# A change to a kernel

A Trainium2 kernel in Tile. Each change is traced through the code before it is run; then its result is given, and at the end why.

## The inputs

The reference program's inputs, by name, type and shape:

~~~text
L0_attn_a_x: float32 [2, 1024, 512]
L0_attn_a_w_in: float32 [2560, 512]
L0_attn_a_w_out: float32 [512, 512]
L0_attn_b_Wq1: float32 [512, 512]
L0_attn_b_Wq2: float32 [512, 512]
L0_attn_b_Wk: float32 [512, 512]
L0_attn_b_Wv: float32 [512, 512]
L0_attn_b_Wlam: float32 [512, 16]
L0_attn_b_Wo: float32 [512, 512]
L0_ffn_w_gate_up: float32 [4096, 512]
L0_ffn_w_proj: float32 [512, 2048]
~~~

## The kernel

This version passes the check below. Parts that the changes do not touch are left out, as marked.

~~~python
import math
from contextlib import ExitStack
import concourse.bass as bass
import concourse.tile as tile
from concourse import mybir
from concourse.bass import ts
from concourse.masks import make_identity
from concourse._compat import with_exitstack
F32 = mybir.dt.float32
F32R = mybir.dt.float32r
BF = mybir.dt.bfloat16
AF = mybir.ActivationFunctionType
ALU = mybir.AluOpType
AX = mybir.AxisListType
P = 128
D = 512
NKC = D // P
NT = 2048
NTT = NT // P
SEQ = 1024
BLK = 512
TPB = BLK // P
NBLK = NT // BLK
HD = 32
CHUNK = 64
CPB = BLK // CHUNK
FF = 2048
NF = FF // P
LN_EPS = 1e-5
RMS_EPS = 1.1920928955078125e-07
A_MIN, A_MAX = 0.6, 0.9995
PREFIX_MIN = 1e-6
TERNARY_CUT = 0.501953125
SCALE_MIN = 1e-8
MASKED = -1e30
# ... lines 36 to 51 left out
):
    nc = tc.nc
    const = ctx.enter_context(tc.tile_pool(name="const", bufs=1))
    xpool = ctx.enter_context(tc.tile_pool(name="xres", bufs=1))
    ps_pools = []
    def open_psum(s, name):
        ps_pools.append((
            s.enter_context(tc.tile_pool(name=f"ps_big_{name}", bufs=2, space=bass.MemoryType.PSUM)),
            s.enter_context(tc.tile_pool(name=f"ps_bank_{name}", bufs=4, space=bass.MemoryType.PSUM)),
        ))
    def big(name):
        return ps_pools[-1][0].tile([P, 2, BLK], F32, tag="big", name=name)
    def bank(name):
        return ps_pools[-1][1].tile([P, BLK], F32, tag="bank", name=name)
    xres = [xpool.tile([P, D], F32, tag=f"x{i}", name=f"x{i}") for i in range(NTT)]
    def load_x(lo, hi):
        for i in range(lo, hi):
            nc.sync.dma_start(out=xres[i], in_=x[ts(i, P), :])
    load_x(0, TPB)
    ident = const.tile([P, P], F32, name="ident")
    make_identity(nc, ident)
    ident16 = const.tile([P, P], BF, name="ident16")
    make_identity(nc, ident16)
    groupmean = const.tile([P, P], BF, name="groupmean")
# ... lines 76 to 78 left out
    ffmean = const.tile([P, 1], F32, name="ffmean")
    nc.vector.memset(ffmean, 1.0 / FF)
    two = const.tile([P, 1], F32, name="two")
    nc.vector.memset(two, 2.0)
    ln_eps = const.tile([P, 1], F32, name="ln_eps")
    nc.vector.memset(ln_eps, LN_EPS)
    rms_eps = const.tile([P, 1], F32, name="rms_eps")
    nc.vector.memset(rms_eps, RMS_EPS)
    def layernorm_stats(pool, tiles, name):
        n = len(tiles)
        mv = pool.tile([P, n, 2], F32, tag="ln_mv", name=f"mv_{name}")
        for j, i in enumerate(tiles):
            st = pool.tile([P, 6], F32, tag="ln_st", name=f"st_{name}_{j}")
            nc.vector.bn_stats(st, xres[i])
            nc.vector.bn_aggr(mv[:, j, :], st)
        rstd = pool.tile([P, n], F32, tag="ln_rstd", name=f"rstd_{name}")
        nc.scalar.activation(rstd, mv[:, :, 1], AF.Sqrt, bias=ln_eps)
        nc.vector.reciprocal(rstd, rstd)
        return mv, rstd
    def normal_transposed(pool, i, j, mv, rstd, name, psum=bank):
        xn = pool.tile([P, D], F32, tag="xn", name=f"xn_{name}")
        nc.vector.tensor_scalar(
            xn, xres[i], mv[:, j, 0:1], rstd[:, j : j + 1], ALU.subtract, ALU.mult
        )
        pt = psum(f"xnt_{name}")
        for c in range(NKC):
            nc.tensor.transpose(pt[:, ts(c, P)], xn[:, ts(c, P)], ident)
        return pt.rearrange("p (c t) -> p c t", c=NKC)
    with ExitStack() as s:
        open_psum(s, "a")
        wa = s.enter_context(tc.tile_pool(name="wa", bufs=1))
        ap_ = s.enter_context(tc.tile_pool(name="a_act", bufs=2))
        w_sec = []
        for i in range(5):
            w = wa.tile([P, NKC, D], F32, tag=f"w_in{i}", name=f"w_in{i}")
# ... lines 114 to 119 left out
        w_out = wa.tile([P, NKC, D], F32, name="w_out")
        nc.sync.dma_start(out=w_out, in_=w_out_t.rearrange("(c p) n -> p c n", p=P))
        load_x(2 * TPB, NTT)
        headmean = wa.tile([P, NKC, 16], F32, name="headmean")
        nc.gpsimd.memset(headmean, 1.0 / HD)
        for base, sign in ((0, 1), (HD - 1, -1)):
# ... lines 126 to 129 left out
        headrow = wa.tile([16, NKC, P], F32, name="headrow")
        nc.gpsimd.memset(headrow, 1.0)
        for base, sign in ((0, 1), (HD - 1, -1)):
# ... lines 133 to 136 left out
        goes_on = wa.tile([P, BLK], F32, name="goes_on")
# ... lines 138 to 140 left out
        for i in range(2):
            z = wa.tile([P, BLK], F32, name=f"a_start{i}")
            nc.gpsimd.memset(z, 0.0)
            a_start.append(z)
        def a_input(t):
            tiles = range(t * TPB, (t + 1) * TPB)
            mv, rstd = layernorm_stats(ap_, tiles, f"a{t}")
            xt = ap_.tile([P, NKC, BLK], F32, tag="xt", name=f"a_xt{t}")
            for j, i in enumerate(tiles):
                pt = normal_transposed(ap_, i, j, mv, rstd, f"a{i}")
                nc.scalar.copy(xt[:, :, ts(j, P)], pt)
            return xt
        def project(po, w, c, xt):
            for k in range(NKC):
                nc.tensor.matmul(
                    po, w[:, k, ts(c, P)], xt[:, k, :], start=(k == 0), stop=(k == NKC - 1)
                )
        before = [None] * NKC
        xt = a_input(0)
        for t in range(NBLK):
            q = ap_.tile([P, NKC, BLK], F32, tag="q", name=f"q{t}", bufs=1)
            pss = bank(f"pss{t}")
            for c in range(NKC):
# ... lines 164 to 166 left out
                sq = ap_.tile([P, BLK], F32, tag="sq", name=f"sq{t}_{c}")
# ... lines 168 to 171 left out
            rq = ap_.tile([16, BLK], F32, tag="rq", name=f"rq{t}")
            nc.scalar.activation(rq, pss[:16, :], AF.Sqrt, bias=rms_eps[:16])
            nc.vector.reciprocal(rq, rq)
            yt = ap_.tile([P, NKC, BLK], F32, tag="yt", name=f"yt{t}", bufs=1)
            for c in range(NKC):
# ... lines 177 to 182 left out
                u = ap_.tile([P, BLK], F32, tag="u", name=f"u{n}")
                nc.scalar.activation(u, kv[:, 0, :], AF.Tanh)
                v = ap_.tile([P, BLK], F32, tag="v", name=f"v{n}")
                nc.scalar.copy(v, kv[:, 1, :])
                a = ap_.tile([P, BLK], F32, tag="a", name=f"a{n}")
                nc.scalar.activation(a, ag[:, 0, :], AF.Sigmoid, bias=two)
                gate = ap_.tile([P, BLK], F32, tag="gate", name=f"gate{n}")
# ... lines 190 to 195 left out
                prefix = ap_.tile([P, BLK], F32, tag="prefix", name=f"prefix{n}")
                nc.vector.tensor_tensor_scan(prefix, a, start, 0.0, ALU.mult, ALU.add)
                inv = ap_.tile([P, BLK], F32, tag="inv", name=f"inv{n}")
# ... lines 199 to 201 left out
                acc = ap_.tile([P, BLK], F32, tag="acc", name=f"acc{n}")
                nc.vector.tensor_tensor_scan(acc, goes_on, u, 0.0, ALU.mult, ALU.add)
                state = ap_.tile([P, CPB + 1], F32, tag=f"state{c}", name=f"state{n}")
# ... lines 205 to 226 left out
                qn = ap_.tile([P, BLK], F32, tag="qn", name=f"qn{n}")
# ... lines 228 to 243 left out
    kept = ctx.enter_context(tc.tile_pool(name="kept", bufs=1, space=bass.MemoryType.DRAM))
    w_kept = [kept.tile([P, 3, D], F32R, tag=f"wk{f}", name=f"w_kept{f}") for f in range(NF)]
    def ternary(pool, dst, src, name):
        w32 = pool.tile([P, D], F32, tag="w32", name=f"w32_{name}", bufs=3)
        nc.sync.dma_start(out=w32, in_=src)
        w16 = pool.tile([P, D], BF, tag="w16", name=f"w16_{name}")
        nc.scalar.copy(w16, w32)
        mag = pool.tile([P, D], BF, tag="mag", name=f"mag_{name}")
        nc.scalar.activation(mag, w32, AF.Abs)
        sign = pool.tile([P, D], BF, tag="sign", name=f"sign_{name}")
# ... lines 254 to 256 left out
        scale = pool.tile([P, D], BF, tag="scale", name=f"scale_{name}")
        nc.vector.tensor_scalar(scale, pm, SCALE_MIN, None, ALU.max)
        q = pool.tile([P, D], BF, tag="q", name=f"q_{name}")
# ... lines 260 to 263 left out
        wq = pool.tile([P, D], BF, tag="wq", name=f"wq_{name}")
        nc.gpsimd.tensor_add(wq, q, w16)
        nc.scalar.copy(dst, wq)
    def ternary_chunk(pool, f, w):
        for e, src in enumerate((
            w_gu[f].rearrange("p c n -> p (c n)"),
            w_gu[NF + f].rearrange("p c n -> p (c n)"),
            w_pt[ts(f, P), :],
        )):
            ternary(pool, w[:, e, :], src, f"{'gud'[e]}{f}")
        nc.sync.dma_start(out=w_kept[f].bitcast(F32), in_=w.bitcast(F32))
    rings = []
    def ring(name):
        return rings[-1].tile([P, BLK], F32, tag="ring", name=name)
    def feed_forward(which, with_quant, store):
        with ExitStack() as s:
            wqp = s.enter_context(tc.tile_pool(name=f"wq{which}", bufs=1))
            ws = [wqp.tile([P, 3, D], F32R, tag=f"w{f}", name=f"w{which}_{f}") for f in range(NF)]
            fp = s.enter_context(tc.tile_pool(name=f"ff{which}", bufs=2))
            rings.append(
                s.enter_context(
                    tc.tile_pool(name=f"ff_ring{which}", bufs=4, space=bass.MemoryType.PSUM)
                )
            )
            ps_out = s.enter_context(
                tc.tile_pool(name=f"ff_out{which}", bufs=1, space=bass.MemoryType.PSUM)
            )
            def ff_input(t):
                tiles = range(t * TPB, (t + 1) * TPB)
                mv, rstd = layernorm_stats(fp, tiles, f"f{which}_{t}")
                xs = fp.tile([P, 2, NKC, BLK], F32R, tag="xs", name=f"xs{which}_{t}")
                for j, i in enumerate(tiles):
                    n = f"f{which}_{i}"
                    pt = normal_transposed(fp, i, j, mv, rstd, n, ring)
                    hi, lo = (xs[:, e, :, ts(j, P)] for e in range(2))
                    nc.scalar.copy(hi, pt)
                    nc.vector.tensor_sub(lo, pt, hi.bitcast(F32))
                return xs
            def gate_up(t, f, xs, ssq):
# ... lines 303 to 311 left out
                h = fp.tile([P, BLK], F32, tag="h", name=f"h{n}")
                nc.scalar.activation(h, pg, AF.Silu)
                nc.vector.tensor_mul(h, h, pu)
                hp = fp.tile([P, 2, BLK], F32R, tag="hs", name=f"hs{n}", bufs=3)
# ... lines 316 to 319 left out
                else:
                    sq = fp.tile([P, BLK], F32, tag="sq", name=f"sq{n}")
# ... lines 322 to 324 left out
            def down(f, hp, po):
                for j in range(TPB):
                    for e in range(2):
                        nc.tensor.matmul(
                            po[j], hp[:, e, ts(j, P)], ws[f][:, 2, :],
                            start=(f == 0 and e == 0), stop=(f == NF - 1 and e == 1),
                        )
            def finish_block(t, ssq, po):
# ... lines 333 to 337 left out
                inv = fp.tile([P, TPB], F32, tag="inv", name=f"inv{which}_{t}")
# ... lines 339 to 354 left out
            def down_one():
                t, f, hp, po, ssq = waiting.pop(0)
                down(f, hp, po)
                if f == NF - 1:
                    finish_block(t, ssq, po)
            for t in range(NBLK):
                ssq = fp.tile([P, BLK], F32, tag="ssq", name=f"ssq{which}_{t}")
                po = [
                    ps_out.tile([P, BLK], F32, tag=f"out{j}", name=f"f_out{which}_{t}_{j}")
# ... lines 364 to 379 left out
    NQ = SEQ // P
    NG = 4
    NH = 16
    QB = BLK // P
    HV = HD + 1
    with ExitStack() as s:
        b1 = s.enter_context(tc.tile_pool(name="b_one", bufs=1))
        b2 = s.enter_context(tc.tile_pool(name="b_two", bufs=2))
        ps_ring = s.enter_context(
            tc.tile_pool(name="b_ring", bufs=3, space=bass.MemoryType.PSUM)
        )
        ps_y = s.enter_context(tc.tile_pool(name="b_y", bufs=2, space=bass.MemoryType.PSUM))
        kd = s.enter_context(tc.tile_pool(name="b_dram", bufs=2, space=bass.MemoryType.DRAM))
        def banks(name, dtype=F32):
            return ps_ring.tile(
                [P, 2, BLK if dtype == F32 else 2 * BLK], dtype, tag="ring", name=name
            )
        causal = b1.tile([P, P], F32, name="causal")
# ... lines 398 to 402 left out
        ones = b1.tile([P, P], BF, name="ones")
        nc.gpsimd.memset(ones, 1.0)
        head_of = b1.tile([32 + NH, NKC, P], F32, name="head_of")
        nc.gpsimd.memset(head_of, 0.0)
        for base in (0, 32):
# ... lines 408 to 411 left out
        rows_of = [slice(0, NH), slice(32, 32 + NH)]
        maxima = []
        for i in range(4):
            m = b1.tile([P, QB, P], BF, name=f"maxima{i}")
            nc.gpsimd.memset(m, 0.0)
            maxima.append(m)
        w_l = b1.tile([P, NKC, NH], F32, name="w_l")
        nc.sync.dma_start(out=w_l, in_=wlam.rearrange("(c p) n -> p c n", p=P))
        val = b1.tile([P, NQ, NH, HV], F32, name="val")
        nc.gpsimd.memset(val[:, :, :, HD:HV], 1.0)
        pairs = [
# ... lines 423 to 425 left out
        xts, scratch, stacks, nmax, lams, totals, shares = {}, {}, {}, {}, {}, {}, {}
        def load_weights(b, g):
            w = b2.tile([P, NKC, D], F32, tag="w", name=f"w_qk{b}_{g}")
            src = wq1 if g < 2 else wq2
            nc.sync.dma_start(
                out=w[:, :, 0:256],
                in_=src[:, ts(g % 2, 256)].rearrange("(c p) n -> p c n", p=P),
            )
            nc.sync.dma_start(
                out=w[:, :, 256:384], in_=wk[:, ts(g, P)].rearrange("(c p) n -> p c n", p=P)
            )
            return w
        def normalise(b):
            tiles = range(b * NQ, (b + 1) * NQ)
            mv, rstd = layernorm_stats(b2, tiles, f"b{b}")
            xt = b1.tile([P, NKC, SEQ], F32, tag="xt", name=f"b_xt{b}")
            for j, i in enumerate(tiles):
                pt = normal_transposed(
                    b2, i, j, mv, rstd, f"b{i}", lambda n: banks(n)[:, 0, :]
                )
                nc.scalar.copy(xt[:, :, ts(j, P)], pt)
            xts[b] = xt
        def values(b, w_v):
            xt = xts[b]
            for j in range(NQ):
                pv = banks(f"pv{b}_{j}")[:, 0, :]
                for k in range(NKC):
                    nc.tensor.matmul(
                        pv, xt[:, k, ts(j, P)], w_v[:, k, :], start=(k == 0), stop=(k == NKC - 1)
                    )
                nc.vector.tensor_copy(
                    val[:, j, :, 0:HD], pv.rearrange("p (h d) -> p h d", d=HD)
                )
        def load_values(b):
            w_v = b2.tile([P, NKC, D], F32, tag="w", name=f"w_v{b}")
            nc.sync.dma_start(out=w_v, in_=wv.rearrange("(c p) n -> p c n", p=P))
            return w_v
        def lambdas(b):
            po = banks(f"pl{b}")
            for e in range(2):
                for k in range(NKC):
                    nc.tensor.matmul(
                        po[rows_of[1], e, :], w_l[:, k, :], xts[b][:, k, ts(e, BLK)],
                        start=(k == 0), stop=(k == NKC - 1),
                    )
            lam = b1.tile([32 + NH, SEQ], F32, tag="lam", name=f"lam{b}")
            nc.scalar.activation(
                lam[rows_of[1]], po[rows_of[1]].rearrange("p e n -> p (e n)"), AF.Sigmoid
            )
            lams[b] = lam
        def project(b, g, kind, w):
            n = f"{b}_{g}_{kind}"
            po = banks(f"pq{n}")
            for e in range(2):
                for k in range(NKC):
                    nc.tensor.matmul(
                        po[:, e, :], w[:, k, ts(kind, P)], xts[b][:, k, ts(e, BLK)],
                        start=(k == 0), stop=(k == NKC - 1),
                    )
            po = po.rearrange("p e n -> p (e n)")
            parts = b2.tile([P, 2, SEQ], F32R, tag="parts", name=f"parts{n}", bufs=1)
            hi, lo = parts[:, 0, :], parts[:, 1, :]
            if kind == 2:
                nc.scalar.copy(hi, po)
                nc.vector.tensor_sub(lo, po, hi.bitcast(F32))
            else:
                scale = 1.0 / math.sqrt(HD)
                nc.scalar.mul(hi, po, scale)
                nc.vector.scalar_tensor_tensor(
                    lo, po, scale, hi.bitcast(F32), ALU.mult, ALU.subtract
                )
            sc = kd.tile([4, 2, HD, SEQ], F32, tag=f"sc{kind}", name=f"sc{n}")
            for e in range(2):
                for i in range(4):
                    nc.sync.dma_start(
                        out=sc[i, e], in_=parts[ts(i, HD), e, :].bitcast(F32)
                    )
            scratch[b, g, kind] = sc
        def load_stack(b, g, kind, i):
            n = f"{b}_{g}_{kind}_{i}"
            sc = scratch[b, g, kind]
            if kind == 2:
                st = b2.tile([P, SEQ], F32R, tag="ks", name=f"ks{n}", bufs=4)
                for r in range(4):
                    nc.sync.dma_start(out=st[ts(r, HD)].bitcast(F32), in_=sc[i, r // 2])
            else:
                st = b2.tile([P, SEQ], F32R, tag="qs", name=f"qs{n}", bufs=6)
                for r in range(2):
                    nc.sync.dma_start(
                        out=st[ts(r, 2 * HD)].bitcast(F32),
                        in_=sc[i].rearrange("e d n -> (e d) n"),
                    )
            stacks[b, g, kind, i] = st
        def load_stacks(pair):
            b, g, p, par = pair
            for e in range(2):
                if par == 0:
                    load_stack(b, g, 2, 2 * p + e)
                load_stack(b, g, par, 2 * p + e)
        def operands(pair, e):
            b, g, p, par = pair
            i = 2 * p + e
            return stacks[b, g, 2, i], stacks[b, g, par, i], 4 * g + i
        def name(pair):
            return "_".join(map(str, pair))
        def maximum_unit(pair, u):
            if u == 0:
                nmax[pair] = b2.tile([P, NQ, 2], F32, tag="nmax", name=f"nmax{name(pair)}")
            jobs = [(j, None) for j in range(QB)]
            jobs += [(j, e) for j in range(QB, NQ) for e in range(2)]
            j, which = jobs[u]
            po = banks(f"s{name(pair)}_{u}")
            nk = (j + 1) * P
            for e in (0, 1) if which is None else (which,):
                ks, qs, _ = operands(pair, e)
                for lo in range(0, nk, BLK):
                    hi = min(nk, lo + BLK)
                    dst = po[:, e if which is None else lo // BLK, 0 : hi - lo]
                    nc.tensor.matmul(dst, qs[:, ts(j, P)], ks[:, lo:hi], start=True, stop=True)
            if which is None:
                diagonal = po[:, :, ts(j, P)]
                nc.vector.tensor_tensor(
                    diagonal, diagonal, causal.unsqueeze(1).to_broadcast([P, 2, P]), ALU.add
                )
                nc.vector.tensor_reduce(
                    nmax[pair][:, j, :], po[:, :, :nk], AX.X, ALU.max, negate=True
                )
            else:
                diagonal = po[:, 1, nk - BLK - P : nk - BLK]
                nc.vector.tensor_add(diagonal, diagonal, causal)
                nc.vector.tensor_reduce(
                    nmax[pair][:, j, which : which + 1],
                    po.rearrange("p e n -> p (e n)")[:, :nk], AX.X, ALU.max, negate=True,
                )
        turned = {}
        n_maxima = [0]
        def split_maxima(pair, half):
            m = maxima[n_maxima[0] % 4]
            n_maxima[0] += 1
            src = nmax[pair][:, ts(half, QB), :]
            part = m.rearrange("p j (e r) -> p j e r", r=HD)[:, :, 0:2, 0:3]
            rest = b2.tile([P, QB, 2], F32, tag="mrest", name=f"mrest{name(pair)}_{half}")
            nc.gpsimd.tensor_copy(part[:, :, :, 0], src)
            nc.gpsimd.tensor_sub(rest, src, part[:, :, :, 0])
            nc.gpsimd.tensor_copy(part[:, :, :, 1], rest)
            nc.gpsimd.tensor_sub(part[:, :, :, 2], rest, part[:, :, :, 1])
            turned[pair, half] = m
        def turn_maxima(pair, half):
            m = turned[pair, half]
            po = banks(f"mt{name(pair)}_{half}", BF)[:, 0, 0:BLK]
            for j in range(QB):
                nc.tensor.transpose(po[:, ts(j, P)], m[:, j, :], ident16)
            mt = b2.tile([P, BLK], BF, tag="mt", name=f"mt_s{name(pair)}_{half}", bufs=4)
            nc.vector.tensor_copy(mt, po)
            turned[pair, half] = mt
        units = [(qb, kb) for qb in range(2) for kb in range((qb + 1) * QB)]
        outs = {}
        def weights_unit(pair, u):
            qb, kb = units[u]
            lo = max(0, kb - qb * QB) * P
            nq = BLK - lo
            q0 = qb * BLK + lo
            po = banks(f"t{name(pair)}_{u}")
            diagonal = kb >= qb * QB
            for e in range(2):
                ks, qs, _ = operands(pair, e)
                nc.tensor.matmul(
                    po[:, e, :nq], ks[:, ts(kb, P)], qs[:, q0 : q0 + nq], start=True, stop=False
                )
            for e in range(2):
                parts = slice(HD * e, HD * e + 3)
                nc.tensor.matmul(
                    po[:, e, :nq], ones[parts], turned[pair, qb][parts, lo:],
                    start=False, stop=True,
                )
            pr = b2.tile([P, 2, BLK], F32, tag="pr", name=f"pr{name(pair)}_{u}", bufs=4)
            nc.scalar.activation(pr[:, :, :nq], po[:, :, :nq], AF.Exp)
            if diagonal:
                nc.gpsimd.affine_select(
                    out=pr[:, :, :P], in_=pr[:, :, :P], compare_op=ALU.is_ge, fill=0.0, base=0,
                    pattern=[[0, 2], [1, P]], channel_multiplier=-1,
                )
            return pr
        def weigh(pair, u, pr):
            b, g, p, par = pair
            qb, kb = units[u]
            lo = max(0, kb - qb * QB) * P
            if kb == 0:
                outs[pair] = ps_y.tile([P, BLK], F32, tag="y", name=f"y{name(pair)}_{qb}")
            y = outs[pair]
            last = kb == (qb + 1) * QB - 1
            for e in range(2):
                h = operands(pair, e)[2]
                nc.tensor.matmul(
                    y[64 * e : 64 * e + HV, lo:], val[:, kb, h, :], pr[:, e, : BLK - lo],
                    start=(kb == 0), stop=last,
                )
            if not last:
                return
            ys = b2.tile([P, BLK], F32, tag="ys", name=f"ys{name(pair)}_{qb}")
            c = g % 2
            if par == 0 and p == 0 and g % 2 == 0 and qb == 0:
                if g == 0:
                    totals[b] = b1.tile([32 + NH, SEQ], F32, tag="tot", name=f"tot{b}")
                    nc.gpsimd.memset(totals[b], 1.0)
                shares[b, g // 2] = b1.tile(
                    [P, NKC, SEQ], F32, tag=f"share{g // 2}", name=f"share{b}_{g // 2}"
                )
            for e in range(2):
                i = 2 * p + e
                rows = slice(64 * e, 64 * e + HV)
                nc.scalar.copy(ys[rows], y[rows])
                nc.sync.dma_start(
                    out=shares[b, g // 2][ts(i, HD), 2 * c + par, ts(qb, BLK)],
                    in_=ys[64 * e : 64 * e + HD],
                )
                h = 8 * c + 2 * i + par
                nc.sync.dma_start(
                    out=totals[b][32 * (g // 2) + h : 32 * (g // 2) + h + 1, ts(qb, BLK)],
                    in_=ys[64 * e + HD : 64 * e + HV],
                )
        def divide(b):
            for e in range(2):
                part = totals[b][:, ts(e, BLK)]
                nc.vector.reciprocal(part, part)
            part = totals[b][rows_of[1]]
            nc.vector.tensor_mul(part, part, lams[b][rows_of[1]])
        def combine(b, c, e):
            r = banks(f"r{b}_{c}_{e}")
            for half in range(2):
                nc.tensor.matmul(
                    r[:, half, :], head_of[rows_of[half], c, :],
                    totals[b][rows_of[half], ts(e, BLK)],
                    start=True, stop=True,
                )
            y1, y2 = (shares[b, half][:, c, ts(e, BLK)] for half in range(2))
            nc.vector.tensor_mul(y1, y1, r[:, 0, :])
            nc.vector.tensor_mul(y2, y2, r[:, 1, :])
            nc.gpsimd.tensor_sub(y1, y1, y2)
        def load_out(b):
            w_o = b2.tile([P, NKC, D], F32, tag="w", name=f"w_o{b}")
            nc.sync.dma_start(out=w_o, in_=wo.rearrange("(c p) n -> p c n", p=P))
            return w_o
        def project_out(b, j, w_o):
            po = banks(f"b_out{b}_{j}")[:, 0, :]
            for k in range(NKC):
                nc.tensor.matmul(
                    po, shares[b, 0][:, k, ts(j, P)], w_o[:, k, :],
                    start=(k == 0), stop=(k == NKC - 1),
                )
            xi = xres[b * NQ + j]
            nc.vector.tensor_add(xi, xi, po)
        def maxima_of(pair):
            for u in range(12):
                maximum_unit(pair, u)
                if u == 3:
                    split_maxima(pair, 0)
                if u == 11:
                    split_maxima(pair, 1)
        beside = {}
        def at(n, step, f, *args):
            beside.setdefault((n, step), []).append((f, args))
        held = {}
        def hold(key, f, *args):
            held[key] = f(*args)
        for n, pair in enumerate(pairs):
            b, g, p, par = pair
            following = pairs[n + 1] if n + 1 < len(pairs) else None
            if following:
                for u in range(12):
                    at(n, u, maximum_unit, following, u)
                at(n, 3, split_maxima, following, 0)
                at(n, 5, turn_maxima, following, 0)
                at(n, 11, split_maxima, following, 1)
                at(n + 1, 1, turn_maxima, following, 1)
            if n + 2 < len(pairs):
                at(n, 2, load_stacks, pairs[n + 2])
            nb, ng = divmod(4 * b + g + 1, NG)
            if p == 0 and nb < NT // SEQ:
                if par == 0:
                    at(n, 0, lambda nb=nb, ng=ng: hold(("w", nb, ng), load_weights, nb, ng))
                    for t, kind in ((5, 2), (9, 0)):
                        at(n, t, lambda nb=nb, ng=ng, k=kind: project(nb, ng, k, held["w", nb, ng]))
                else:
                    at(n, 5, lambda nb=nb, ng=ng: project(nb, ng, 1, held["w", nb, ng]))
            if g == 2 and p == 1 and par == 0 and b + 1 < NT // SEQ:
                at(n, 0, normalise, b + 1)
            if g == 3 and p == 1 and b + 1 < NT // SEQ:
                if par == 0:
                    at(n, 0, lambda b=b: hold(("v", b + 1), load_values, b + 1))
                else:
                    at(n + 1, 0, lambda b=b: values(b + 1, held["v", b + 1]))
                    at(n + 1, 1, lambda b=b: hold(("o", b), load_out, b))
                    at(n + 1, 2, lambda b=b: divide(b))
                    at(n + 1, 3, lambda b=b: lambdas(b + 1))
                    for c in range(NKC):
                        for e in range(2):
                            at(n + 1, 4 + 2 * c + e, combine, b, c, e)
                    for j in range(NQ):
                        at(n + 2, j, lambda b=b, j=j: project_out(b, j, held["o", b]))
        normalise(0)
        w0, wv0 = load_weights(0, 0), load_values(0)
        for kind in (2, 0, 1):
            project(0, 0, kind, w0)
# ... lines 730 to 733 left out
        maxima_of(pairs[0])
        turn_maxima(pairs[0], 0)
        turn_maxima(pairs[0], 1)
        waiting = []
        for n, pair in enumerate(pairs):
            for u in range(12):
                pr = weights_unit(pair, u)
                if n and u == 0 and pairs[n][0] != pairs[n - 1][0]:
                    while waiting:
                        weigh(*waiting.pop(0))
                for f, args in beside.get((n, u), ()):
                    f(*args)
                waiting.append((pair, u, pr))
                if len(waiting) > 3:
                    weigh(*waiting.pop(0))
                    weigh(*waiting.pop(0))
        while waiting:
            weigh(*waiting.pop(0))
# ... lines 752 to 759 left out
_INS = [
# ... lines 761 to 774 left out
):
# ... lines 776 to 780 left out
    def by_parity(w):
        w = _np.asarray(w).reshape(D, 2, 4, 2, HD)
        return w.transpose(0, 1, 3, 2, 4).reshape(D, D)
# ... lines 784 to 797 left out
    arrays, args = {}, []
    for name, a in zip(_INS, given):
        a = _np.ascontiguousarray(a)
        arrays[f"in_{name}_dram"] = a
        args.append(
            nc.dram_tensor(
# ... lines 804 to 806 left out
    args.append(nc.dram_tensor("out_dram", (NT, D), F32, kind="ExternalOutput").ap())
# ... lines 808 to 812 left out
~~~

## The check

Each version is built for the chip and then run in the instruction-level simulator with its race detector on. The run must end, and the outputs must be finite and agree with the reference within bounds. A version can fail by a data race, a semaphore race, a deadlock, NaN or inf, wrong values, a read of memory that it has not written, or a refusal by the build. The simulator fills memory that was never written with NaN and refuses most reads of bytes that still belong to an earlier tile. Tile gives a tile its slot at its first write; tiles of one tag take their slots in the order in which the code first writes them, while other ready work may be reordered; a deadlock over slots is found when the kernel is built. The race detector takes semaphore waits and drains, with what follows from them, as order. Queue order serves between TensorE's matmuls and transposes, except in the row-tile case below; on another engine it does not order a compute instruction's write after an earlier compute instruction's read, whatever the distance. It also counts as data races, when nothing orders them, two engines on one PSUM bank and 32-partition quadrant, reads included; two matmuls from different row tiles of one tiling mode into one bank and quadrant; and two Pool instructions in which different Q7 cores both read or both write the same 16 partitions, the cores being counted from each operand's start partition. A wait on an engine's compute instruction covers its earlier compute instructions. Most reads of SBUF or PSUM bytes last written under another tensor's name are refused, padding included.

## Change 1, to the kernel above

~~~diff
--- before.py
+++ after.py
@@ -386,13 +386,13 @@
         b1 = s.enter_context(tc.tile_pool(name="b_one", bufs=1))
         b2 = s.enter_context(tc.tile_pool(name="b_two", bufs=2))
         ps_ring = s.enter_context(
-            tc.tile_pool(name="b_ring", bufs=3, space=bass.MemoryType.PSUM)
+            tc.tile_pool(name="b_ring", bufs=7, space=bass.MemoryType.PSUM)
         )
-        ps_y = s.enter_context(tc.tile_pool(name="b_y", bufs=2, space=bass.MemoryType.PSUM))
+        ps_y = s.enter_context(tc.tile_pool(name="b_y", bufs=1, space=bass.MemoryType.PSUM))
         kd = s.enter_context(tc.tile_pool(name="b_dram", bufs=2, space=bass.MemoryType.DRAM))
-        def banks(name, dtype=F32):
+        def ring_bank(name, dtype=F32):
             return ps_ring.tile(
-                [P, 2, BLK if dtype == F32 else 2 * BLK], dtype, tag="ring", name=name
+                [P, BLK if dtype == F32 else 2 * BLK], dtype, tag="ring", name=name
             )
         causal = b1.tile([P, P], F32, name="causal")
         nc.gpsimd.memset(causal, 0.0)
@@ -417,13 +417,14 @@
             maxima.append(m)
         w_l = b1.tile([P, NKC, NH], F32, name="w_l")
         nc.sync.dma_start(out=w_l, in_=wlam.rearrange("(c p) n -> p c n", p=P))
-        val = b1.tile([P, NQ, NH, HV], F32, name="val")
+        val = b1.tile([P, NQ, NH + 1, HV], F32, name="val")
         nc.gpsimd.memset(val[:, :, :, HD:HV], 1.0)
+        nc.gpsimd.memset(val[:, :, NH, 0:HD], 0.0)
         pairs = [
             (b, g, p, par)
             for b in range(NT // SEQ) for g in range(NG) for p in range(2) for par in range(2)
         ]
-        xts, scratch, stacks, nmax, lams, totals, shares = {}, {}, {}, {}, {}, {}, {}
+        stats, xts, scratch, stacks, nmax, lams, totals, shares = {}, {}, {}, {}, {}, {}, {}, {}
         def load_weights(b, g):
             w = b2.tile([P, NKC, D], F32, tag="w", name=f"w_qk{b}_{g}")
             src = wq1 if g < 2 else wq2
@@ -435,55 +436,48 @@
                 out=w[:, :, 256:384], in_=wk[:, ts(g, P)].rearrange("(c p) n -> p c n", p=P)
             )
             return w
-        def normalise(b):
-            tiles = range(b * NQ, (b + 1) * NQ)
-            mv, rstd = layernorm_stats(b2, tiles, f"b{b}")
-            xt = b1.tile([P, NKC, SEQ], F32, tag="xt", name=f"b_xt{b}")
-            for j, i in enumerate(tiles):
-                pt = normal_transposed(
-                    b2, i, j, mv, rstd, f"b{i}", lambda n: banks(n)[:, 0, :]
-                )
-                nc.scalar.copy(xt[:, :, ts(j, P)], pt)
-            xts[b] = xt
+        def normal_stats(b):
+            stats[b] = layernorm_stats(b2, range(b * NQ, (b + 1) * NQ), f"b{b}")
+            xts[b] = b1.tile([P, NKC, SEQ], F32, tag="xt", name=f"b_xt{b}")
+        def normalise(b, j):
+            i = b * NQ + j
+            pt = normal_transposed(b2, i, j, *stats[b], f"b{i}", ring_bank)
+            nc.scalar.copy(xts[b][:, :, ts(j, P)], pt)
         def values(b, w_v):
             xt = xts[b]
             for j in range(NQ):
-                pv = banks(f"pv{b}_{j}")[:, 0, :]
+                pv = ring_bank(f"pv{b}_{j}")
                 for k in range(NKC):
                     nc.tensor.matmul(
                         pv, xt[:, k, ts(j, P)], w_v[:, k, :], start=(k == 0), stop=(k == NKC - 1)
                     )
                 nc.vector.tensor_copy(
-                    val[:, j, :, 0:HD], pv.rearrange("p (h d) -> p h d", d=HD)
+                    val[:, j, 0:NH, 0:HD], pv.rearrange("p (h d) -> p h d", d=HD)
                 )
         def load_values(b):
             w_v = b2.tile([P, NKC, D], F32, tag="w", name=f"w_v{b}")
             nc.sync.dma_start(out=w_v, in_=wv.rearrange("(c p) n -> p c n", p=P))
             return w_v
         def lambdas(b):
-            po = banks(f"pl{b}")
+            lam = b1.tile([32 + NH, SEQ], F32, tag="lam", name=f"lam{b}")
             for e in range(2):
+                po = ring_bank(f"pl{b}_{e}")
                 for k in range(NKC):
                     nc.tensor.matmul(
-                        po[rows_of[1], e, :], w_l[:, k, :], xts[b][:, k, ts(e, BLK)],
+                        po[rows_of[1]], w_l[:, k, :], xts[b][:, k, ts(e, BLK)],
                         start=(k == 0), stop=(k == NKC - 1),
                     )
-            lam = b1.tile([32 + NH, SEQ], F32, tag="lam", name=f"lam{b}")
-            nc.scalar.activation(
-                lam[rows_of[1]], po[rows_of[1]].rearrange("p e n -> p (e n)"), AF.Sigmoid
-            )
+                nc.scalar.activation(lam[rows_of[1], ts(e, BLK)], po[rows_of[1]], AF.Sigmoid)
             lams[b] = lam
-        def project(b, g, kind, w):
+        def project(b, g, kind, e, w):
             n = f"{b}_{g}_{kind}"
-            po = banks(f"pq{n}")
-            for e in range(2):
-                for k in range(NKC):
-                    nc.tensor.matmul(
-                        po[:, e, :], w[:, k, ts(kind, P)], xts[b][:, k, ts(e, BLK)],
-                        start=(k == 0), stop=(k == NKC - 1),
-                    )
-            po = po.rearrange("p e n -> p (e n)")
-            parts = b2.tile([P, 2, SEQ], F32R, tag="parts", name=f"parts{n}", bufs=1)
+            po = ring_bank(f"pq{n}_{e}")
+            for k in range(NKC):
+                nc.tensor.matmul(
+                    po, w[:, k, ts(kind, P)], xts[b][:, k, ts(e, BLK)],
+                    start=(k == 0), stop=(k == NKC - 1),
+                )
+            parts = b2.tile([P, 2, BLK], F32R, tag="parts", name=f"parts{n}_{e}")
             hi, lo = parts[:, 0, :], parts[:, 1, :]
             if kind == 2:
                 nc.scalar.copy(hi, po)
@@ -494,13 +488,14 @@
                 nc.vector.scalar_tensor_tensor(
                     lo, po, scale, hi.bitcast(F32), ALU.mult, ALU.subtract
                 )
-            sc = kd.tile([4, 2, HD, SEQ], F32, tag=f"sc{kind}", name=f"sc{n}")
-            for e in range(2):
+            if e == 0:
+                scratch[b, g, kind] = kd.tile([4, 2, HD, SEQ], F32, tag=f"sc{kind}", name=f"sc{n}")
+            sc = scratch[b, g, kind]
+            for r in range(2):
                 for i in range(4):
                     nc.sync.dma_start(
-                        out=sc[i, e], in_=parts[ts(i, HD), e, :].bitcast(F32)
-                    )
-            scratch[b, g, kind] = sc
+                        out=sc[i, r, :, ts(e, BLK)], in_=parts[ts(i, HD), r, :].bitcast(F32)
+                    )
         def load_stack(b, g, kind, i):
             n = f"{b}_{g}_{kind}_{i}"
             sc = scratch[b, g, kind]
@@ -528,51 +523,55 @@
             return stacks[b, g, 2, i], stacks[b, g, par, i], 4 * g + i
         def name(pair):
             return "_".join(map(str, pair))
-        def maximum_unit(pair, u):
-            if u == 0:
-                nmax[pair] = b2.tile([P, NQ, 2], F32, tag="nmax", name=f"nmax{name(pair)}")
-            jobs = [(j, None) for j in range(QB)]
-            jobs += [(j, e) for j in range(QB, NQ) for e in range(2)]
-            j, which = jobs[u]
-            po = banks(f"s{name(pair)}_{u}")
-            nk = (j + 1) * P
-            for e in (0, 1) if which is None else (which,):
-                ks, qs, _ = operands(pair, e)
-                for lo in range(0, nk, BLK):
-                    hi = min(nk, lo + BLK)
-                    dst = po[:, e if which is None else lo // BLK, 0 : hi - lo]
-                    nc.tensor.matmul(dst, qs[:, ts(j, P)], ks[:, lo:hi], start=True, stop=True)
-            if which is None:
-                diagonal = po[:, :, ts(j, P)]
-                nc.vector.tensor_tensor(
-                    diagonal, diagonal, causal.unsqueeze(1).to_broadcast([P, 2, P]), ALU.add
-                )
+        max_banks = [
+            [(0, 0, 128, (0, 1)), (1, 0, 256, (0, 1)), (2, 0, 384, (0,)), (2, 0, 384, (1,))],
+            [(j, 0, 512, (e,)) for j in (3, 4) for e in range(2)],
+            [(4, 512, 128, (0, 1)), (5, 0, 512, (0,)), (5, 0, 512, (1,))],
+            [(5, 512, 256, (0, 1)), (6, 0, 512, (0,)), (6, 0, 512, (1,))],
+            [(6, 512, 384, (0,)), (6, 512, 384, (1,)), (7, 0, 512, (0,))],
+            [(7, 0, 512, (1,)), (7, 512, 512, (0,)), (7, 512, 512, (1,))],
+        ]
+        def maxima_step(pair, step):
+            if step == 0:
+                nmax[pair] = b2.tile([P, 2, NQ, 2], F32, tag="nmax", name=f"nmax{name(pair)}")
+            for i, (j, first, nk, heads) in enumerate(max_banks[step]):
+                po = ring_bank(f"s{name(pair)}_{step}_{i}")[:, : len(heads) * nk]
+                po = po.rearrange("p (e n) -> p e n", n=nk)
+                for x, e in enumerate(heads):
+                    ks, qs, _ = operands(pair, e)
+                    nc.tensor.matmul(
+                        po[:, x, :], qs[:, ts(j, P)], ks[:, first : first + nk],
+                        start=True, stop=True,
+                    )
+                if first + nk == (j + 1) * P:
+                    diagonal = po[:, :, nk - P :]
+                    nc.vector.tensor_tensor(
+                        diagonal, diagonal,
+                        causal.unsqueeze(1).to_broadcast([P, len(heads), P]), ALU.add,
+                    )
                 nc.vector.tensor_reduce(
-                    nmax[pair][:, j, :], po[:, :, :nk], AX.X, ALU.max, negate=True
-                )
-            else:
-                diagonal = po[:, 1, nk - BLK - P : nk - BLK]
-                nc.vector.tensor_add(diagonal, diagonal, causal)
-                nc.vector.tensor_reduce(
-                    nmax[pair][:, j, which : which + 1],
-                    po.rearrange("p e n -> p (e n)")[:, :nk], AX.X, ALU.max, negate=True,
+                    nmax[pair][:, first // BLK, j, heads[0] : heads[-1] + 1], po,
+                    AX.X, ALU.max, negate=True,
                 )
         turned = {}
         n_maxima = [0]
         def split_maxima(pair, half):
             m = maxima[n_maxima[0] % 4]
             n_maxima[0] += 1
-            src = nmax[pair][:, ts(half, QB), :]
-            part = m.rearrange("p j (e r) -> p j e r", r=HD)[:, :, 0:2, 0:3]
+            src = nmax[pair][:, 0, ts(half, QB), :]
+            if half:
+                nc.gpsimd.tensor_tensor(src, src, nmax[pair][:, 1, ts(half, QB), :], ALU.min)
+            part = m.rearrange("p j (d e r) -> p j d e r", d=2, e=2)
             rest = b2.tile([P, QB, 2], F32, tag="mrest", name=f"mrest{name(pair)}_{half}")
-            nc.gpsimd.tensor_copy(part[:, :, :, 0], src)
-            nc.gpsimd.tensor_sub(rest, src, part[:, :, :, 0])
-            nc.gpsimd.tensor_copy(part[:, :, :, 1], rest)
-            nc.gpsimd.tensor_sub(part[:, :, :, 2], rest, part[:, :, :, 1])
+            nc.gpsimd.tensor_copy(part[:, :, 0, :, 0], src)
+            nc.gpsimd.tensor_sub(rest, src, part[:, :, 0, :, 0])
+            nc.gpsimd.tensor_copy(part[:, :, 0, :, 1], rest)
+            nc.gpsimd.tensor_sub(part[:, :, 0, :, 2], rest, part[:, :, 0, :, 1])
+            nc.gpsimd.tensor_copy(part[:, :, 1, :, 0:3], part[:, :, 0, :, 0:3])
             turned[pair, half] = m
         def turn_maxima(pair, half):
             m = turned[pair, half]
-            po = banks(f"mt{name(pair)}_{half}", BF)[:, 0, 0:BLK]
+            po = ring_bank(f"mt{name(pair)}_{half}", BF)[:, 0:BLK]
             for j in range(QB):
                 nc.tensor.transpose(po[:, ts(j, P)], m[:, j, :], ident16)
             mt = b2.tile([P, BLK], BF, tag="mt", name=f"mt_s{name(pair)}_{half}", bufs=4)
@@ -580,32 +579,40 @@
             turned[pair, half] = mt
         units = [(qb, kb) for qb in range(2) for kb in range((qb + 1) * QB)]
         outs = {}
-        def weights_unit(pair, u):
-            qb, kb = units[u]
-            lo = max(0, kb - qb * QB) * P
-            nq = BLK - lo
-            q0 = qb * BLK + lo
-            po = banks(f"t{name(pair)}_{u}")
-            diagonal = kb >= qb * QB
-            for e in range(2):
-                ks, qs, _ = operands(pair, e)
-                nc.tensor.matmul(
-                    po[:, e, :nq], ks[:, ts(kb, P)], qs[:, q0 : q0 + nq], start=True, stop=False
-                )
-            for e in range(2):
-                parts = slice(HD * e, HD * e + 3)
-                nc.tensor.matmul(
-                    po[:, e, :nq], ones[parts], turned[pair, qb][parts, lo:],
-                    start=False, stop=True,
-                )
-            pr = b2.tile([P, 2, BLK], F32, tag="pr", name=f"pr{name(pair)}_{u}", bufs=4)
-            nc.scalar.activation(pr[:, :, :nq], po[:, :, :nq], AF.Exp)
-            if diagonal:
-                nc.gpsimd.affine_select(
-                    out=pr[:, :, :P], in_=pr[:, :, :P], compare_op=ALU.is_ge, fill=0.0, base=0,
-                    pattern=[[0, 2], [1, P]], channel_multiplier=-1,
-                )
-            return pr
+        def weights_step(pair, step):
+            made, banks = [], {}
+            for u in (2 * step, 2 * step + 1):
+                qb, kb = units[u]
+                lo = max(0, kb - qb * QB) * P
+                made.append((u, kb, lo, BLK - lo, kb >= qb * QB))
+            for u, kb, lo, nq, _ in made:
+                for e in range(2):
+                    ks, qs, _ = operands(pair, e)
+                    banks[u, e] = ring_bank(f"t{name(pair)}_{u}_{e}")
+                    q0 = (qb + 1) * BLK - nq
+                    nc.tensor.matmul(
+                        banks[u, e][:, :nq], ks[:, ts(kb, P)], qs[:, q0 : q0 + nq],
+                        start=True, stop=False,
+                    )
+            for i, (u, kb, lo, nq, _) in enumerate(made):
+                for e in range(2):
+                    rows = slice(64 * i + 32 * e, 64 * i + 32 * e + 3)
+                    nc.tensor.matmul(
+                        banks[u, e][:, :nq], ones[rows], turned[pair, qb][rows, lo:],
+                        start=False, stop=True,
+                    )
+            steps = []
+            for u, kb, lo, nq, diagonal in made:
+                pr = b2.tile([P, 2, BLK], F32, tag="pr", name=f"pr{name(pair)}_{u}", bufs=4)
+                for e in range(2):
+                    nc.scalar.activation(pr[:, e, :nq], banks[u, e][:, :nq], AF.Exp)
+                if diagonal:
+                    nc.gpsimd.affine_select(
+                        out=pr[:, :, :P], in_=pr[:, :, :P], compare_op=ALU.is_ge, fill=0.0,
+                        base=0, pattern=[[0, 2], [1, P]], channel_multiplier=-1,
+                    )
+                steps.append((pair, u, pr))
+            return steps
         def weigh(pair, u, pr):
             b, g, p, par = pair
             qb, kb = units[u]
@@ -617,7 +624,9 @@
             for e in range(2):
                 h = operands(pair, e)[2]
                 nc.tensor.matmul(
-                    y[64 * e : 64 * e + HV, lo:], val[:, kb, h, :], pr[:, e, : BLK - lo],
+                    y[64 * e : 64 * e + 64, lo:],
+                    val[:, kb].rearrange("p h d -> p (h d)")[:, HV * h : HV * h + 64],
+                    pr[:, e, : BLK - lo],
                     start=(kb == 0), stop=last,
                 )
             if not last:
@@ -631,10 +640,9 @@
                 shares[b, g // 2] = b1.tile(
                     [P, NKC, SEQ], F32, tag=f"share{g // 2}", name=f"share{b}_{g // 2}"
                 )
+            nc.scalar.copy(ys, y)
             for e in range(2):
                 i = 2 * p + e
-                rows = slice(64 * e, 64 * e + HV)
-                nc.scalar.copy(ys[rows], y[rows])
                 nc.sync.dma_start(
                     out=shares[b, g // 2][ts(i, HD), 2 * c + par, ts(qb, BLK)],
                     in_=ys[64 * e : 64 * e + HD],
@@ -651,23 +659,21 @@
             part = totals[b][rows_of[1]]
             nc.vector.tensor_mul(part, part, lams[b][rows_of[1]])
         def combine(b, c, e):
-            r = banks(f"r{b}_{c}_{e}")
-            for half in range(2):
+            y1, y2 = (shares[b, half][:, c, ts(e, BLK)] for half in range(2))
+            for half, y in enumerate((y1, y2)):
+                r = ring_bank(f"r{b}_{c}_{e}_{half}")
                 nc.tensor.matmul(
-                    r[:, half, :], head_of[rows_of[half], c, :],
-                    totals[b][rows_of[half], ts(e, BLK)],
+                    r, head_of[rows_of[half], c, :], totals[b][rows_of[half], ts(e, BLK)],
                     start=True, stop=True,
                 )
-            y1, y2 = (shares[b, half][:, c, ts(e, BLK)] for half in range(2))
-            nc.vector.tensor_mul(y1, y1, r[:, 0, :])
-            nc.vector.tensor_mul(y2, y2, r[:, 1, :])
+                nc.vector.tensor_mul(y, y, r)
             nc.gpsimd.tensor_sub(y1, y1, y2)
         def load_out(b):
             w_o = b2.tile([P, NKC, D], F32, tag="w", name=f"w_o{b}")
             nc.sync.dma_start(out=w_o, in_=wo.rearrange("(c p) n -> p c n", p=P))
             return w_o
         def project_out(b, j, w_o):
-            po = banks(f"b_out{b}_{j}")[:, 0, :]
+            po = ring_bank(f"b_out{b}_{j}")
             for k in range(NKC):
                 nc.tensor.matmul(
                     po, shares[b, 0][:, k, ts(j, P)], w_o[:, k, :],
@@ -675,13 +681,7 @@
                 )
             xi = xres[b * NQ + j]
             nc.vector.tensor_add(xi, xi, po)
-        def maxima_of(pair):
-            for u in range(12):
-                maximum_unit(pair, u)
-                if u == 3:
-                    split_maxima(pair, 0)
-                if u == 11:
-                    split_maxima(pair, 1)
+        STEPS = len(max_banks)
         beside = {}
         def at(n, step, f, *args):
             beside.setdefault((n, step), []).append((f, args))
@@ -692,63 +692,75 @@
             b, g, p, par = pair
             following = pairs[n + 1] if n + 1 < len(pairs) else None
             if following:
-                for u in range(12):
-                    at(n, u, maximum_unit, following, u)
-                at(n, 3, split_maxima, following, 0)
-                at(n, 5, turn_maxima, following, 0)
-                at(n, 11, split_maxima, following, 1)
+                at(n, 2, split_maxima, following, 0)
+                at(n, 3, turn_maxima, following, 0)
+                at(n + 1, 0, split_maxima, following, 1)
                 at(n + 1, 1, turn_maxima, following, 1)
             if n + 2 < len(pairs):
-                at(n, 2, load_stacks, pairs[n + 2])
+                at(n, 1, load_stacks, pairs[n + 2])
             nb, ng = divmod(4 * b + g + 1, NG)
             if p == 0 and nb < NT // SEQ:
+                def part(kind, e, nb=nb, ng=ng):
+                    return lambda: project(nb, ng, kind, e, held["w", nb, ng])
                 if par == 0:
                     at(n, 0, lambda nb=nb, ng=ng: hold(("w", nb, ng), load_weights, nb, ng))
-                    for t, kind in ((5, 2), (9, 0)):
-                        at(n, t, lambda nb=nb, ng=ng, k=kind: project(nb, ng, k, held["w", nb, ng]))
+                    for t, kind, e in ((1, 2, 0), (2, 2, 1), (4, 0, 0), (5, 0, 1)):
+                        at(n, t, part(kind, e))
                 else:
-                    at(n, 5, lambda nb=nb, ng=ng: project(nb, ng, 1, held["w", nb, ng]))
-            if g == 2 and p == 1 and par == 0 and b + 1 < NT // SEQ:
-                at(n, 0, normalise, b + 1)
+                    for t, e in ((2, 0), (4, 1)):
+                        at(n, t, part(1, e))
+            if g == 2 and p == 1 and b + 1 < NT // SEQ:
+                if par == 0:
+                    at(n, 0, normal_stats, b + 1)
+                for t in range(4):
+                    at(n, 1 + t, normalise, b + 1, 4 * par + t)
             if g == 3 and p == 1 and b + 1 < NT // SEQ:
                 if par == 0:
                     at(n, 0, lambda b=b: hold(("v", b + 1), load_values, b + 1))
                 else:
                     at(n + 1, 0, lambda b=b: values(b + 1, held["v", b + 1]))
-                    at(n + 1, 1, lambda b=b: hold(("o", b), load_out, b))
-                    at(n + 1, 2, lambda b=b: divide(b))
-                    at(n + 1, 3, lambda b=b: lambdas(b + 1))
+                    at(n + 1, 0, lambda b=b: hold(("o", b), load_out, b))
+                    at(n + 1, 1, lambda b=b: divide(b))
+                    at(n + 1, 1, lambda b=b: lambdas(b + 1))
                     for c in range(NKC):
                         for e in range(2):
-                            at(n + 1, 4 + 2 * c + e, combine, b, c, e)
+                            at(n + 1, 2 + c, combine, b, c, e)
                     for j in range(NQ):
-                        at(n + 2, j, lambda b=b, j=j: project_out(b, j, held["o", b]))
-        normalise(0)
+                        at(n + 2, j // 2, lambda b=b, j=j: project_out(b, j, held["o", b]))
+        normal_stats(0)
         w0, wv0 = load_weights(0, 0), load_values(0)
+        for j in range(NQ):
+            normalise(0, j)
         for kind in (2, 0, 1):
-            project(0, 0, kind, w0)
+            for e in range(2):
+                project(0, 0, kind, e, w0)
         load_stacks(pairs[0])
         load_stacks(pairs[1])
         values(0, wv0)
         lambdas(0)
-        maxima_of(pairs[0])
+        for step in range(STEPS):
+            maxima_step(pairs[0], step)
+            if step == 1:
+                split_maxima(pairs[0], 0)
+        split_maxima(pairs[0], 1)
         turn_maxima(pairs[0], 0)
         turn_maxima(pairs[0], 1)
+        ordered = ExitStack()
+        ordered.enter_context(tc.manual_schedule(engines={mybir.EngineType.PE}))
         waiting = []
         for n, pair in enumerate(pairs):
-            for u in range(12):
-                pr = weights_unit(pair, u)
-                if n and u == 0 and pairs[n][0] != pairs[n - 1][0]:
-                    while waiting:
-                        weigh(*waiting.pop(0))
-                for f, args in beside.get((n, u), ()):
+            for step in range(STEPS):
+                made = weights_step(pair, step)
+                for w in waiting:
+                    weigh(*w)
+                waiting = made
+                for f, args in beside.get((n, step), ()):
                     f(*args)
-                waiting.append((pair, u, pr))
-                if len(waiting) > 3:
-                    weigh(*waiting.pop(0))
-                    weigh(*waiting.pop(0))
-        while waiting:
-            weigh(*waiting.pop(0))
+                if n + 1 < len(pairs):
+                    maxima_step(pairs[n + 1], step)
+        for w in waiting:
+            weigh(*w)
+        ordered.close()
         w_o = load_out(1)
         divide(1)
         for e in range(2):
~~~

### Trace

1. The hunks, in order.
 - PSUM: tag `ring` goes from 3 two-bank slots to 7 one-bank slots; tag `y` from 2 slots to 1; `banks` becomes `ring_bank`.
 - `val` gains a 17th head block, with two memsets.
 - `normalise` is split into `normal_stats` and per-tile calls.
 - `values`, `lambdas` and `project` use one bank at a time; `parts` becomes 2 x [P, 2, 512]; scratch is written in halves.
 - `maximum_unit` becomes `maxima_step` over `max_banks`; `nmax` gains a dimension.
 - `split_maxima` takes a min and duplicates its parts; `turn_maxima` uses one bank.
 - `weights_step` makes two units, with bias matmuls at rows 0, 32, 64, 96.
 - `weigh` writes 64 rows per head and copies all of `y`.
 - `combine` and `project_out` use single banks.
 - The schedule goes from 12 slots per pair to 6; PE is put under `tc.manual_schedule`; the main loop weighs the previous step's units.

2. PSUM space. A ring tile is [P, 512] F32 or [P, 1024] BF, 2 KiB either way: 7 + 1 = 8 banks, exactly the bank count the Trainium skill's PSUM page gives. `parts` stays 8 KiB per partition (2 x 4 KiB against 1 x 8 KiB). `val` grows by 8*33*4 = 1056 bytes and `nmax` by 128; small.

3. Is `val` read unwritten by `[:, HV*h : HV*h + 64]`? For h = 15 the columns are 495..558 of 17*33 = 561. Block 16 holds columns 528..560: 0..31 are zeroed by `memset(val[:, :, NH, 0:HD], 0.0)`, and column 32 by the ones memset. For lower h the extra 31 columns are the next head's values. The output rows 33..63 are finite and unused by the DMAs. `y` at kb = 0 has lo = 0, so all 128 rows and 512 columns are written before `nc.scalar.copy(ys, y)`. Closed.

4. `max_banks` by hand. Step 0, j = 1: two heads of 256 fill one bank; each `start=True` clears bits, not data, and nothing accumulates. The diagonal test holds for (0,128), (1,256), (2,384), (3,512), (4,512+128), (5,512+256), (6,512+384), (7,512+512), and fails for the first halves of j >= 4. The first plane of `nmax` is written for j 0..7 and the second for j 4..7; `split_maxima` reads the second only with half = 1. The values are negated, so `ALU.min` joins them correctly. Half 0 is split at (n,2), after steps 0 and 1; half 1 at (n+1,0), after step 5. Closed.

5. `weights_step`: does `qb` leak from the first loop? Units 0..3 have qb 0 and 4..11 qb 1; pairs (0,1), (2,3), (4,5)... never straddle. `q0 = (qb + 1) * BLK - nq` equals qb*512 + lo. The transposed rows 64*d + 32*e + r carry the parts for both d. Each bias matmul goes to its own bank, so no two of the four row tiles share one. `turned[pair, 1]` is ready at step 1, used from step 2. Four ring banks are open at most before their Exp reads. `pr`: two from the last step and two new, 4 slots, and the pair before those was weighed a step earlier. Closed.

6. Stacks and projections. Kind 2 is finished at (n,2), kind 0 at (n,5), kind 1 at (n+1,4) of the p = 0 pairs; the next group's p = 0 stacks load at (n+2,1) and (n+3,1). `xts[1]` replaces `xts[0]` at n = 10, 11; batch 0's last projection is at (9,4), and batch 1's first at (12,1). Closed.

7. Single-slot tags at the batch change. `shares` lie in `b1` with bufs=1, tags `share0`, `share1`. Batch 0's `shares[0, 0]` is last read by `project_out`, registered with n = 15 by `at(n + 2, j // 2, ...)`: j = 0,1 at (17,0), ..., j = 6,7 at (17,3). Batch 1's `shares[1, 0]` is first written by the DMA in `weigh` for pair 16. That slot is given only when all accessors of `shares[0, 0]` are done, so the DMA waits for `project_out(0, 7)`. `totals[1]` similarly waits for the combines at (16,2)..(16,5).

8. Question: does a PE instruction ahead of `project_out(0, 7)` need that DMA? `weigh` runs one step after its units are made, and before that step's `beside` calls.
 - (16,2): units 2, 3 of pair 16 are weighed; kb = 3 ends qb 0. `ys` number A takes slot 0 of 2. Its DMAs into `shares[1, 0]` wait as in step 7, so A stays held.
 - (17,0): units 10, 11 of pair 16 end qb 1. `ys` B takes slot 1, with DMAs to `shares[1, 0]` waiting too.
 - (17,2): units 2, 3 of pair 17 end its qb 0. `ys` C needs slot 0, hence A's DMAs. So `nc.scalar.copy(ys, y)` cannot run, and the only `y` slot stays held.
 - (17,3): `weigh` takes units 4, 5, made at (17,2). Unit 4 is (qb 1, kb 0), so `outs[pair] = ps_y.tile(...)` takes a new `y`, first written by the PE matmul. It needs the held slot.

9. Which comes first on PE? In step 3 of pair 17 the code writes `for w in waiting: weigh(*w)` before `for f, args in beside.get((n, step), ())`. So the unit-4 matmul stands ahead of `project_out(0, 6)` and `project_out(0, 7)`. `ordered.enter_context(tc.manual_schedule(engines={mybir.EngineType.PE}))` holds PE to the written order, by its name and the variable's name `ordered`. The loop is: unit-4 matmul -> `y` slot -> copy to C -> A's slot -> A's DMA -> `shares[0, 0]`'s slot -> `project_out(0, 7)` -> behind the unit-4 matmul on PE.

10. Could a spare slot break the loop? `ys` is in `b2` with no `bufs` override: 2. `ps_y` is now 1. `share0` is 1. With a second `y` slot unit 4 would have gone ahead, and with PE free to reorder, `project_out` could be issued first, since its inputs come only from the combines, `load_out` and a ring bank. The old code had both freedoms; the change removes both. The loop does not depend on timing.

11. Remaining places. `combine` uses row tiles 0 and 32 in separate banks; `lambdas` writes each half of `lam` before it is stored in `lams`; `divide(0)` at (16,1) follows pair 15's last weigh at (16,0). The `feed_forward` lines left out do not bear on this.

12. Weighing: data flow, banks and initialised bytes hold up. The slot cycle at (17,3) is certain if PE keeps the written order, and is met when the build allocates slots, before any simulation. The remaining doubt is the exact meaning of `manual_schedule`. The forecast is a deadlock found at build.

Verdict before the run: it deadlocks (chance of passing: 10 in 100).

### Result

The version was refused by the build.

~~~text
AssertionError: tensor_tensor on nc.gpsimd: min with in0 dt.float32, in1 dt.float32 and out dt.float32 has no Pool-engine datapath: with a floating-point out the Pool engine runs only pow, or add, subtract and mult on floating-point inputs (neuron-cc: NCC_IBIR766 "the Pool engine only supports pow/add/subtract/mult for float TensorTensor", or NCC_IXCG966 / NCC_IXCG083 when in0 is a 32- or 64-bit integer); use nc.vector.tensor_tensor
  line 821, in kernel: kernel_body(tc, *args)
  line 745, in kernel_body: split_maxima(pairs[0], 1)
  line 563, in split_maxima: nc.gpsimd.tensor_tensor(src, src, nmax[pair][:, 1, ts(half, QB), :], ALU.min)
~~~

## Trying a fix

The message refuses a Pool `tensor_tensor` with `ALU.min` on float32 inputs and output: for a floating-point output, Pool runs only pow, or add, subtract and mult. Change 1 set this off with the new line under `if half:` in `split_maxima`, first traced by `split_maxima(pairs[0], 1)`. Step 4 checked only its sense. The repair needs the same minimum on VectorE, which the message names; the other printed Pool `tensor_tensor` forms are adds or subtracts. The refusal also came before slots were allocated, so it hid the cycle of steps 7 to 9. There, `project_out(0, 7)` must stand ahead of the weigh of unit 4 at (17,3). Spreading the eight calls by `j // 3` ends them at (17,2), with no extra buffer and PE order kept.

~~~diff
--- before.py
+++ after.py
@@ -561,5 +561,5 @@
             src = nmax[pair][:, 0, ts(half, QB), :]
             if half:
-                nc.gpsimd.tensor_tensor(src, src, nmax[pair][:, 1, ts(half, QB), :], ALU.min)
+                nc.vector.tensor_tensor(src, src, nmax[pair][:, 1, ts(half, QB), :], ALU.min)
             part = m.rearrange("p j (d e r) -> p j d e r", d=2, e=2)
             rest = b2.tile([P, QB, 2], F32, tag="mrest", name=f"mrest{name(pair)}_{half}")
@@ -727,5 +727,5 @@
                             at(n + 1, 2 + c, combine, b, c, e)
                     for j in range(NQ):
-                        at(n + 2, j // 2, lambda b=b, j=j: project_out(b, j, held["o", b]))
+                        at(n + 2, j // 3, lambda b=b, j=j: project_out(b, j, held["o", b]))
         normal_stats(0)
         w0, wv0 = load_weights(0, 0), load_values(0)
~~~

VectorE takes the float minimum, and Tile orders it between the reductions and the Pool copies. The combines end at (16,5), so the projections at (17,0) to (17,2) have their inputs and release `shares[0, 0]` before unit 4 asks PE for the only `y` slot. No space total changes. The remaining risks are another slot cycle under `manual_schedule`, ring pressure from three projections in a step, and the untried row tiles at 64 and 96. A pass is somewhat likelier than not. Chance of passing: 66 in 100.

The patched version passed the check.

The run confirms that the patched version builds and passes, though it was not run on a chip. The `nc.vector` line cures the refusal and gives up only Pool's share of that work. The `nc.vector` hunk was not run alone, so the slot cycle is not proven. The cause's "must stand ahead of the weigh of unit 4" is too strong: by step 8's count, a third `ys` slot would also break the cycle.

## Why change 1 failed

The rule that decides the case comes from the message: Pool's `tensor_tensor` has no minimum for a floating-point output. `nmax` is F32, so the operation belongs on VectorE.

The line stands under `if half:`, so the prologue's `split_maxima(pairs[0], 0)` skips it, and the next call stops the build before the main loop. The earlier kernel joined the key halves inside one `nc.vector.tensor_reduce` over a two-bank tile and needed no minimum.

On a chip. The build refuses this version, so no program exists and nothing reaches a chip.

The trace in hindsight. Step 4 went wrong. It says the values are negated, so `ALU.min` "joins them correctly", and closes. It never asked whether `nc.gpsimd` runs a float32 `ALU.min`. Step 1 wrote only that `split_maxima` "takes a min", dropping the engine. The printed line shows engine, operation and, through `nmax`, the dtype. The neighbouring Pool calls use only copy and subtract, so `min` was the one new operation there and called for a check.

Step 12 forecast the slot cycle as what the build would meet. Even if real, it arises when slots are allocated, after tracing; the refused call stands in the prologue.

The cycle of steps 7 to 10 was never run: the failing build stopped before it, and the patched version no longer has that loop, since its last `project_out` stands at (17,2), ahead of the unit-4 matmul at (17,3). Whether the old placement would have deadlocked is not shown.

To carry over. When a change adds a `tensor_tensor` on `nc.gpsimd` with a floating-point output, check the ALU operation and the input dtypes against what the message allows (pow, or add, subtract and mult on floating-point inputs) before checking its arithmetic. A refusal while the kernel is traced comes before any deadlock over slots.
